# A change to a kernel

A Trainium2 kernel in Tile for eight cores. Each change is traced through the code before it is run; then its result is given, and at the end why.

## The inputs

From the reference program:

~~~python
kernel_name = 'mk_decoder_postln_d1_seqx_r2_db4401'
~~~

The reference program's inputs, by name, type and shape, before any split over the cores:

~~~text
x: bfloat16 [16, 256, 512]
ctx_1024: bfloat16 [16, 256, 512]
L0_attn_ln_gamma: bfloat16 [512]
L0_attn_ln_beta: bfloat16 [512]
L0_attn_Wq: bfloat16 [512, 512]
L0_attn_bq: bfloat16 [512]
L0_attn_Wk: bfloat16 [512, 512]
L0_attn_bk: bfloat16 [512]
L0_attn_Wv: bfloat16 [512, 512]
L0_attn_bv: bfloat16 [512]
L0_attn_Wo: bfloat16 [512, 512]
L0_attn_bo: bfloat16 [512]
L0_xattn_Wq: bfloat16 [512, 1024]
L0_xattn_Wk: bfloat16 [512, 1024]
L0_xattn_Wv: bfloat16 [512, 1024]
L0_xattn_Wo: bfloat16 [1024, 512]
L0_ffn_Wr: bfloat16 [512, 8]
L0_ffn_W1: bfloat16 [8, 512, 2048]
L0_ffn_b1: bfloat16 [8, 2048]
L0_ffn_W2: bfloat16 [8, 2048, 512]
L0_ffn_b2: bfloat16 [8, 512]
~~~

## The kernel

This version passes the check below.

~~~python
import math
import numpy as np
import concourse.bass as bass
import concourse.tile as tile
from concourse import mybir
from concourse.libnrt import CoreAddress, logical_to_physical_core_id
from concourse.replica_groups import get_dma_mask_from_physical
BF = mybir.dt.bfloat16
F32 = mybir.dt.float32
U32 = mybir.dt.uint32
ALU = mybir.AluOpType
ACT = mybir.ActivationFunctionType
P = 128
EPS = 1e-5
def input_shard_spec():
    ax = ("core_a", "core_b", "hbm")
    return {"x": (ax, None, None), "ctx_1024": (ax, None, None)}
def _tables():
    import ml_dtypes
    inv = 1.0 / 10000.0 ** (np.arange(0, 32, 2, dtype=np.float32) / 32.0)
    fr = np.arange(256, dtype=np.float32)[:, None] * inv[None, :].astype(np.float32)
    d = np.arange(P) % 32
    cos = np.cos(fr)[:, d // 2].T
    sin = np.sin(fr)[:, d // 2].T * np.where(d % 2 == 0, -1.0, 1.0)[:, None]
    ident = np.eye(P)
    perm = np.zeros((P, P))
    perm[np.arange(P), np.arange(P) ^ 1] = 1.0
    tab = np.concatenate([ident, perm, cos, cos, sin, sin], axis=1)
    return tab.astype(ml_dtypes.bfloat16)
class Sched:
    BANKS = 8
    def __init__(self):
        self.t = 0.0
        self.busy = {"act": 0.0, "dve": 0.0, "pool": 0.0}
        self.ev = {}
        self.free = []
        self.streams = []
    def pe(self, cost):
        self.t += cost
    def on(self, eng, cost, after=None):
        t = max(self.busy[eng], (self.t if after is None else after) + 0.12) + cost
        self.busy[eng] = t
        return t
    def done(self, t, n=1):
        self.free += [t] * n
    def add(self, gen, prio):
        self.streams.append([prio, gen, 0.0, 0])
        self.streams.sort(key=lambda q: q[0])
        self.step(next(q for q in self.streams if q[1] is gen))
    def step(self, st):
        r = next(st[1], "end")
        if isinstance(r, str):
            self.streams.remove(st)
        else:
            st[2], st[3] = r
    def ready(self, st):
        w = st[2]
        if not isinstance(w, (int, float)):
            w = self.ev.get(w, 1e9)
        if st[3] and len(self.free) >= self.BANKS:
            w = max(w, self.free[st[3] - self.BANKS - 1])
        return w
    def run(self, until=None):
        while self.streams and not (until is not None and until in self.ev):
            rs = [(self.ready(q), q) for q in self.streams]
            go = [q for r, q in rs if r <= self.t + 0.05]
            if not go:
                t = min(r for r, _ in rs)
                assert t < 1e8, [(q[2], q[3]) for q in self.streams]
                self.t = t
                continue
            self.step(go[0])
class K:
    def __init__(self, tc, ins, outs):
        self.tc, self.nc, self.ins, self.out = tc, tc.nc, ins, outs[0]
    def run(self):
        tc, nc = self.tc, self.nc
        from contextlib import ExitStack
        with ExitStack() as st:
            self.c = st.enter_context(tc.sbuf_pool(name="keep", bufs=1))
            self.wp = st.enter_context(tc.sbuf_pool(name="wts", bufs=8))
            self.wk = st.enter_context(tc.sbuf_pool(name="small", bufs=2))
            self.ps = st.enter_context(tc.psum_pool(name="ps", bufs=2))
            nc.scalar.preload_act_table_set("natural_log_exp_and_others")
            st.enter_context(tc.manual_schedule(engines={mybir.EngineType.PE, mybir.EngineType.Activation}))
            with tc.sbuf_pool(name="attn", bufs=1) as self.a:
                S = self.S = Sched()
                S.t = 3.2
                self.load()
                self.prep()
                self.ln1()
                S.add(self.ctx_k(), 5)
                S.add(self.front(), 0)
                S.add(self.chain_b(0), 1)
                S.add(self.chain_b(1), 2)
                S.add(self.ctx_v(), 3)
                S.run(until="exp1")
                S.run(until="routed0")
                S.run(until=("out", 1))
                self.guard()
                nc.scalar.preload_act_table_set("gelu_and_others")
            self.f = st.enter_context(tc.sbuf_pool(name="ffn", bufs=1, reuse_waits="tile"))
            self.every = [[self.f.tile([P, 7, 512], BF, name=f"every{b}{t}") for t in range(2)] for b in range(2)]
            self.cc = st.enter_context(tc.collective(
                replica_groups=[list(range(8))],
                shared_outs=[self.every[b][t][:] for b in range(2) for t in range(2)], sems=4))
            S.add(self.ffn1(0), 3)
            S.run()
            S.add(self.ffn2(0), 0)
            S.run()
            S.add(self.ffn1(1), 0)
            for t in range(2):
                self.finish(0, t)
            S.run()
            nc.scalar.preload_act_table_set("natural_log_exp_and_others")
            S.add(self.ffn2(1), 0)
            S.run()
    def wtile(self):
        return self.wp.tile([P, 4096], BF, name="w", tag="w")
    def load(self):
        nc, c, A, ins = self.nc, self.c, self.a, self.ins
        self.ctx = A.tile([P, 4, 512], BF, name="ctx", tag="cx")
        self.x = A.tile([P, 4, 512], BF, name="x")
        tab = nc.inline_tensor(_tables(), "rope_tab")
        self.pm = c.tile([P, 256], BF, name="pm")
        self.cs = A.tile([P, 1024], BF, name="cs")
        nc.scalar.dma_start(out=self.pm[:], in_=tab[:, 0:256])
        self.ident = self.pm[:, 0:128]
        self.perm = self.pm[:, 128:256]
        self.cos = self.cs[:, 0:512]
        self.sin = self.cs[:, 512:1024]
        for b in range(2):
            nc.sync.dma_start(out=self.ctx[:, 2 * b:2 * b + 2, :], in_=ins["ctx_1024"][b].rearrange("(t p) d -> p t d", p=P))
        self.xWk = [None, None]
        wt = self.wtile()
        wv = wt[:].rearrange("p (h k f) -> p h k f", h=2, k=4)
        for h in range(2):
            nc.sync.dma_start(out=wv[:, h], in_=ins["L0_xattn_Wk"][:, h * 512:(h + 1) * 512].rearrange("(k p) f -> p k f", p=P))
            self.xWk[h] = wv[:, h]
            if h == 0:
                for b in range(2):
                    nc.scalar.dma_start(out=self.x[:, 2 * b:2 * b + 2, :], in_=ins["x"][b].rearrange("(t p) d -> p t d", p=P))
        self.vec = A.tile([24, 128], BF, name="vec")
        for i, n in enumerate(["ln_gamma", "ln_beta", "bq", "bk", "bv"]):
            nc.gpsimd.dma_start(out=self.vec[4 * i:4 * i + 4, :], in_=ins["L0_attn_" + n].rearrange("(k p) -> k p", p=P))
        self.bo = A.tile([1, 512], BF, name="bo")
        def ld(eng, ap, k, name=None):
            t = self.wtile() if name is None else A.tile([P, 4096], BF, name=name)
            v = t[:].rearrange("p (k f) -> p k f", k=k)
            eng.dma_start(out=v, in_=ap.rearrange("(k p) f -> p k f", p=P))
            return v
        t1 = self.wtile()
        t2 = self.wtile()
        a = t1[:].rearrange("p (w k f) -> p w k f", w=2, k=4)
        b = t2[:].rearrange("p (w k f) -> p w k f", w=2, k=4)
        self.Wq, self.Wk, self.Wv = a[:, 0], a[:, 1], b[:, 0]
        self.Wo = A.tile([P, 4, 512], BF, name="Wo")[:]
        for dst, n in ((self.Wq, "Wq"), (self.Wk, "Wk"), (self.Wv, "Wv"), (self.Wo, "Wo")):
            nc.sync.dma_start(out=dst, in_=ins["L0_attn_" + n].rearrange("(k p) f -> p k f", p=P))
            if n == "Wq":
                nc.scalar.dma_start(out=self.cs[:], in_=tab[:, 256:1280])
        nc.gpsimd.dma_start(out=self.bo[:], in_=ins["L0_attn_bo"].rearrange("(o f) -> o f", o=1))
        self.xWv = ld(nc.sync, ins["L0_xattn_Wv"], 4)
        self.xWq = ld(nc.sync, ins["L0_xattn_Wq"], 4, "xWq")
        self.xWo = ld(nc.sync, ins["L0_xattn_Wo"], 8, "xWo")
        self.Wrb = A.tile([P, 4, 8], BF, name="Wrb")
        nc.sync.dma_start(out=self.Wrb[:], in_=ins["L0_ffn_Wr"].rearrange("(k p) e -> p k e", p=P))
        self.b1 = c.tile([8, 2048], BF, name="b1")
        nc.sync.dma_start(out=self.b1[:], in_=ins["L0_ffn_b1"][:, :])
        self.b2 = c.tile([8, 512], BF, name="b2")
        nc.sync.dma_start(out=self.b2[:], in_=ins["L0_ffn_b2"][:, :])
        self.rs, self.xs, self.rt, self.ch, self.tq, self.xqT, self.ao, self.xo = ({} for _ in range(8))
        self.x1T = [A.tile([P, 4, 256], BF, name=f"x1T{b}") for b in range(2)]
        self.x2T = [c.tile([P, 4, 256], BF, name=f"x2T{b}") for b in range(2)]
        self.xr = [[c.tile([P, 512], F32, name=f"xr{b}{t}") for t in range(2)] for b in range(2)]
        self.rec = A.tile([P, 4, 32], F32, name="rec")
        rec = [self.rec[:, i, :].rearrange("p (t h) -> p t h", t=2) for i in range(4)]
        self.rec1, self.rec2 = rec[:2], rec[2:]
        self.safe, self.fixed = False, {}
        self.eps = c.tile([P, 1], F32, name="eps")
        nc.vector.memset(self.eps[:], EPS)
        self.one_r = c.tile([1, P], F32, name="one_r")
        nc.vector.memset(self.one_r[:], 1.0)
        self.one_cb = c.tile([P, 1], BF, name="one_cb")
        nc.vector.memset(self.one_cb[:], 1.0)
        self.one_rb = c.tile([1, P], BF, name="one_rb")
        nc.vector.memset(self.one_rb[:], 1.0)
    def fix(self, name, shape, dt=F32):
        if name not in self.fixed:
            self.fixed[name] = self.c.tile(shape, dt, name=name)
        return self.fixed[name]
    def ln_sums(self, src, mv=None):
        nc = self.nc
        st = self.wk.tile([P, 6], F32, name="st", tag="st", bufs=4)
        mv = self.wk.tile([P, 2], F32, name="mv", tag="mv", bufs=4) if mv is None else mv
        nc.vector.bn_stats(st[:], src)
        nc.vector.bn_aggr(mv[:], st[:])
        return mv
    def ln_rstd(self, mv, rs=None):
        nc = self.nc
        rs = self.wk.tile([P, 2], F32, name="rs", tag="rs", bufs=6) if rs is None else rs
        nc.scalar.activation(rs[:, 0:1], mv[:, 1:2], ACT.Ln, bias=self.eps[:])
        nc.scalar.activation(rs[:, 0:1], rs[:, 0:1], ACT.Exp, scale=-0.5)
        return rs
    def ln_rstd_dve(self, mv, rs=None):
        nc = self.nc
        rs = self.wk.tile([P, 2], F32, name="rs", tag="rs", bufs=6) if rs is None else rs
        w = self.wk.tile([P, 4], F32, name="nw", tag="nw", bufs=4)
        v, h, y = w[:, 0:1], w[:, 1:2], w[:, 2:3]
        I32 = mybir.dt.int32
        nc.vector.tensor_scalar(v, mv[:, 1:2], EPS, None, op0=ALU.add)
        nc.vector.tensor_scalar(w[:, 3:4].bitcast(I32), v.bitcast(I32), 1, None, op0=ALU.arith_shift_right)
        nc.vector.tensor_scalar(y.bitcast(I32), w[:, 3:4].bitcast(I32), -1, 0x5F3759DF, op0=ALU.mult, op1=ALU.add)
        nc.vector.tensor_scalar(h, v, -0.5, None, op0=ALU.mult)
        t = w[:, 3:4]
        for i in range(3):
            nc.vector.scalar_tensor_tensor(t, y, h, y, op0=ALU.mult, op1=ALU.mult)
            nc.vector.scalar_tensor_tensor(rs[:, 0:1] if i == 2 else y, t, 1.5, y, op0=ALU.add, op1=ALU.mult)
        return rs
    def ln_stats(self, src, dve=False):
        mv = self.ln_sums(src)
        return mv, self.ln_rstd_dve(mv) if dve else self.ln_rstd(mv)
    def mm(self, dt=F32, shape=None):
        return self.ps.tile(shape or [P, 512], dt, name="pb", tag="pb", bufs=8)
    def prep(self):
        nc, c, A = self.nc, self.c, self.a
        self.ctxT = A.tile([P, 4, 512], BF, name="ctxT")
        for t in range(4):
            pt = self.mm(BF, [P, 4, 128])
            for k in range(4):
                nc.tensor.transpose(pt[:, k, :], self.ctx[:, t, k * 128:(k + 1) * 128], self.ident)
            nc.scalar.copy(self.ctxT[:, :, t * 128:(t + 1) * 128], pt[:])
    def ln1(self):
        nc, c, A = self.nc, self.c, self.a
        xh = A.tile([P, 4, 512], BF, name="xh", tag="cx")
        for t in range(4):
            mv, rs = self.ln_stats(self.x[:, t, :])
            nc.vector.tensor_scalar(xh[:, t, :], self.x[:, t, :], mv[:, 0:1], rs[:, 0:1], op0=ALU.subtract, op1=ALU.mult)
        self.xh = xh
        self.Wr = c.tile([P, 4, 8], F32, name="Wr")
        nc.gpsimd.tensor_copy(self.Wr[:], self.Wrb[:])
    def front(self):
        nc, A, S = self.nc, self.a, self.S
        yield 12.5, 1
        xh = self.xh
        pv = self.mm(BF, [P, 20])
        nc.tensor.transpose(pv[:], self.vec[0:20, :], self.ident[0:20, 0:20])
        self.col = A.tile([P, 20], F32, name="col")
        nc.vector.tensor_copy(self.col[:], pv[:])
        self.bvc = A.tile([P, 4], BF, name="bvc")
        nc.vector.tensor_copy(self.bvc[:], pv[:, 16:20])
        S.pe(0.1)
        S.done(S.on("dve", 0.2))
        self.xnT = A.tile([P, 4, 512], BF, name="xnT")
        for k in range(4):
            yield 0, 1
            pt = self.mm(BF, [P, 512])
            for t in range(4):
                nc.tensor.transpose(pt[:, t * 128:(t + 1) * 128], xh[:, t, k * 128:(k + 1) * 128], self.ident)
            nc.vector.tensor_scalar(self.xnT[:, k, :], pt[:], self.col[:, k:k + 1], self.col[:, 4 + k:5 + k], op0=ALU.mult, op1=ALU.add)
            S.pe(0.27)
            tx = S.on("dve", 0.6)
            S.done(tx)
        self.qT = [A.tile([P, 512], BF, name=f"qT{m}") for m in range(4)]
        self.kT = [A.tile([P, 512], BF, name=f"kT{m}") for m in range(4)]
        pend = []
        def rope(qb, dst, name):
            p2 = self.mm()
            nc.tensor.matmul(p2[:], lhsT=self.perm, rhs=qb[:], start=True, stop=True)
            t1 = A.tile([P, 512], BF, name="t1", tag="t1", bufs=2)
            nc.gpsimd.tensor_tensor(t1[:], qb[:], self.cos, ALU.mult)
            t2 = A.tile([P, 512], BF, name="t2", tag="t2", bufs=2)
            nc.vector.tensor_tensor(t2[:], p2[:], self.sin, ALU.mult)
            nc.vector.tensor_tensor(dst[:], t1[:], t2[:], ALU.add)
            S.pe(0.26)
            S.done(S.on("dve", 0.6))
            S.ev[name] = S.on("dve", 0.4) + 0.15
        tm = tx
        for m in range(4):
            for W, dst, bc, name in ((self.Wq, self.qT[m], 8, ("q", m)), (self.Wk, self.kT[m], 12, ("k", m))):
                yield tm, 1
                p = self.mm()
                for k in range(4):
                    nc.tensor.matmul(p[:], lhsT=W[:, k, m * 128:(m + 1) * 128], rhs=self.xnT[:, k, :], start=(k == 0), stop=(k == 3))
                qb = A.tile([P, 512], BF, name="qb", tag="qb", bufs=3)
                nc.scalar.activation(qb[:], p[:], ACT.Identity, bias=self.col[:, bc + m:bc + m + 1])
                S.pe(1.05)
                tq = S.on("act", 0.48)
                S.done(tq)
                if pend:
                    yield pend[0][3], 1
                    rope(*pend.pop()[:3])
                pend.append((qb, dst, name, tq))
            if m == 0:
                yield from self.vproj()
        yield pend[0][3], 1
        rope(*pend.pop()[:3])
        yield from self.brow()
    def ctx_k(self):
        nc, A, S = self.nc, self.a, self.S
        self.xkT = [A.tile([P, 512], BF, name=f"xkT{m}") for m in range(8)]
        self.xv = [A.tile([P, 2, 16, 65], BF, name=f"xv{b}") for b in range(2)]
        for m in range(8):
            yield 6.3, 1
            p = self.mm()
            for k in range(4):
                nc.tensor.matmul(p[:], lhsT=self.xWk[m // 4][:, k, (m % 4) * 128:(m % 4 + 1) * 128], rhs=self.ctxT[:, k, :], start=(k == 0), stop=(k == 3))
            nc.scalar.copy(self.xkT[m][:], p[:])
            S.pe(1.2)
            S.done(S.on("act", 0.48))
        for b in range(2):
            nc.gpsimd.memset(self.xv[b][:, :, :, 64:65], 1.0)
        S.ev["xk"] = S.t + 0.7
    def ctx_v(self):
        nc, S = self.nc, self.S
        yield "xk", 1
        for t in range(4):
            for h in range(2):
                yield 19.5, 1
                p = self.mm()
                for k in range(4):
                    nc.tensor.matmul(p[:], lhsT=self.ctxT[:, k, t * 128:(t + 1) * 128], rhs=self.xWv[:, k, h * 512:(h + 1) * 512], start=(k == 0), stop=(k == 3))
                nc.vector.tensor_copy(self.xv[t // 2][:, t % 2, h * 8:(h + 1) * 8, 0:64], p[:].rearrange("p (h d) -> p h d", h=8))
                S.pe(1.05)
                tx = S.on("dve", 0.6)
                S.done(tx)
            if t % 2:
                S.ev["xv", t // 2] = tx
    def vproj(self):
        nc, A, S = self.nc, self.a, self.S
        self.v = [A.tile([P, 16, 33], BF, name=f"v{t}") for t in range(4)]
        for t in range(4):
            nc.gpsimd.memset(self.v[t][:, :, 32:33], 1.0)
        for t in range(4):
            yield 0, 1
            p = self.mm()
            for k in range(4):
                nc.tensor.matmul(p[:], lhsT=self.xnT[:, k, t * 128:(t + 1) * 128], rhs=self.Wv[:, k, :], start=(k == 0), stop=(k == 3))
            nc.scalar.copy(self.v[t][:, :, 0:32], p[:].rearrange("p (h d) -> p h d", h=16))
            S.pe(1.05)
            tx = S.on("act", 0.48)
            S.done(tx)
            S.ev["v", t] = tx
    def brow(self):
        nc, A, S = self.nc, self.a, self.S
        yield 0, 1
        pb = self.mm()
        for k in range(4):
            nc.tensor.matmul(pb[0:1, :], lhsT=self.bvc[:, k:k + 1], rhs=self.Wo[:, k, :], start=(k == 0), stop=(k == 3))
        br = self.br = A.tile([1, 512], F32, name="br")
        nc.vector.tensor_tensor(br[:], pb[0:1, :], self.bo[:], ALU.add)
        S.pe(1.05)
        tx = S.on("dve", 0.6)
        S.done(tx)
        yield tx, 1
        pbb = self.mm()
        nc.tensor.matmul(pbb[:], lhsT=self.one_r[:], rhs=br[:], start=True, stop=True)
        S.pe(0.9)
        for t in range(4):
            nc.vector.scalar_tensor_tensor(self.xr[t // 2][t % 2][:], self.x[:, t, :], 2.0, pbb[:], op0=ALU.mult, op1=ALU.add)
            tx = S.on("dve", 0.66)
        S.done(tx)
    def chain_b(self, b):
        S = self.S
        yield from self.attn(b)
        yield from self.ln(b, "x1", self.x1T[b])
        yield from self.xq(b)
        yield from self.xattn(b)
        S.ev["out", b] = S.t
        yield from self.ln(b, "x2", self.x2T[b])
        yield from self.route(b)
    def attn(self, b):
        nc, A, S = self.nc, self.a, self.S
        sc_ = 1.0 / math.sqrt(32.0)
        o = b * 256
        ao = [A.tile([P, 2, 256], BF, name=f"ao{b}{i}") for i in range(2)]
        rec = self.rec1[b]
        es, aoT = {}, {}
        def S_(i):
            m, pr = i // 2, i % 2
            if self.safe:
                e = A.tile([P, 2, 512], BF, name="e", tag="e", bufs=5)
                for j in range(2):
                    r = pr * 64 + 32 * j
                    self.safe_e(e[:, j, :], self.qT[m][r:r + 32, o:o + 256], self.kT[m][r:r + 32, o:o + 256], r, 32, sc_, False,
                                {(0, 0): 0, (0, 1): 128, (1, 1): 256})
                es[i] = e, 0.0
                return
            s = [self.ps.tile([P, 512], F32, name="pb", tag="pb", bufs=8) for _ in range(2)]
            for kb in range(2):
                for j in range(2):
                    r = pr * 64 + 32 * j
                    n0 = 128 * kb
                    nc.tensor.matmul(s[j][:, kb * 256:kb * 256 + 256 - n0],
                                     lhsT=self.kT[m][r:r + 32, o + kb * 128:o + kb * 128 + 128],
                                     rhs=self.qT[m][r:r + 32, o + n0:o + 256],
                                     start=True, stop=True, tile_position=(r, 0))
            e = A.tile([P, 2, 512], BF, name="e", tag="e", bufs=5)
            S.pe(0.35)
            for j in range(2):
                nc.scalar.activation(e[:, j, 0:384], s[j][:, 0:384], ACT.Exp, scale=sc_)
                tx = S.on("act", 0.372)
            S.done(tx, 2)
            d = e[:].rearrange("p j (c q) -> p j c q", c=2)[:, :, :, 0:128]
            nc.gpsimd.affine_select(d, d, pattern=[[0, 2], [0, 2], [1, 128]], compare_op=ALU.is_ge, fill=0.0, base=0, channel_multiplier=-1)
            es[i] = e, S.on("pool", 0.56, tx)
        def AV(m):
            av = self.ps.tile([P, 2, 4, 33], F32, name="pb", tag="pb", bufs=8)
            for g in range(4):
                e, j = es[2 * m + g // 2][0], g % 2
                h = m * 4 + g
                nc.tensor.matmul(av[:, 0, g, :], lhsT=e[:, j, 0:128], rhs=self.v[2 * b][:, h, :], start=True, stop=True)
                nc.tensor.matmul(av[:, 1, g, :], lhsT=e[:, j, 128:256], rhs=self.v[2 * b][:, h, :], start=True, stop=False)
                nc.tensor.matmul(av[:, 1, g, :], lhsT=e[:, j, 256:384], rhs=self.v[2 * b + 1][:, h, :], start=False, stop=True)
            rc = rec[:, :, m * 4:m * 4 + 4]
            nc.vector.reciprocal(rc, av[:, :, :, 32])
            nc.vector.tensor_tensor(ao[m // 2][:, :, m % 2 * 128:m % 2 * 128 + 128].rearrange("p t (h d) -> p t h d", h=4),
                                    av[:, :, :, 0:32], rc.unsqueeze(3).to_broadcast([P, 2, 4, 32]), ALU.mult)
            S.pe(0.33)
            S.on("dve", 0.15)
            tx = S.on("dve", 0.36)
            S.done(tx)
            return tx
        def T(i):
            pt = self.mm(BF, [P, 2, 2, 128])
            for t in range(2):
                for k in range(2):
                    nc.tensor.transpose(pt[:, t, k, :], ao[i][:, t, k * 128:(k + 1) * 128], self.ident)
            aoT[i] = A.tile([P, 2, 2, 128], BF, name="aoT", tag="aoT", bufs=4)
            nc.vector.tensor_copy(aoT[i][:], pt[:])
            S.pe(0.27)
            tx = S.on("dve", 0.6)
            S.done(tx)
            return tx
        yield ("v", 2 * b + 1), 0
        for m in range(4):
            yield ("q", m), 0
            yield ("k", m), 2
            S_(2 * m)
            yield 0, 2
            S_(2 * m + 1)
            if m:
                yield es[2 * m - 1][1], 1
                tx = AV(m - 1)
                if m == 3:
                    yield tx, 1
                    T(0)
        yield es[7][1], 1
        tx = AV(3)
        yield tx, 1
        tx = T(1)
        for t in range(2):
            yield tx, 1
            p = self.mm()
            for k in range(4):
                nc.tensor.matmul(p[:], lhsT=aoT[k // 2][:, t, k % 2, :], rhs=self.Wo[:, k, :], start=(k == 0), stop=(k == 3))
            S.pe(1.05)
            self.add(b, t, p)
    def add(self, b, t, p):
        nc, S = self.nc, self.S
        xf, rs = self.xr[b][t], self.rs.get((b, t))
        if rs is None:
            nc.vector.tensor_tensor(xf[:], p[:], xf[:], ALU.add)
        else:
            nc.vector.scalar_tensor_tensor(xf[:], xf[:], rs[:, 0:1], p[:], op0=ALU.mult, op1=ALU.add)
        S.done(S.on("dve", 0.66))
        self.tq[b, t] = self.ln_sums(xf[:], self.fix(f"mv{b}{t}", [P, 2])), S.on("dve", 0.75)
    def ln(self, b, name, xT):
        nc, S = self.nc, self.S
        out = []
        late = name == "x2" and b == 1
        for t in range(2):
            mv, tx = self.tq[b, t]
            yield tx, 0
            if late:
                rs = self.ln_rstd_dve(mv, self.fix(f"rs{name}{b}{t}", [P, 2]))
                ta = S.on("dve", 1.3, tx)
            else:
                rs = self.ln_rstd(mv, self.fix(f"rs{name}{b}{t}", [P, 2]))
                ta = S.on("act", 0.5, tx)
            self.rs[b, t] = rs
            xb = self.wk.tile([P, 512], BF, name="xb", tag="xb", bufs=4)
            xf = self.xr[b][t]
            nc.vector.tensor_scalar(xb[:], xf[:], mv[:, 0:1], rs[:, 0:1], op0=ALU.subtract, op1=ALU.mult)
            td = S.on("dve", 0.4, ta) + (3.0 if late else 0.0)
            out.append((xb, td))
        self.xs[b] = out[0][0], out[1][0]
        self.xst = td
        for t in range(2):
            xb, td = out[t]
            yield td, 1
            pt = self.mm(BF, [P, 4, 128])
            for k in range(4):
                nc.tensor.transpose(pt[:, k, :], xb[:, k * 128:(k + 1) * 128], self.ident)
            nc.vector.tensor_copy(xT[:, :, t * 128:(t + 1) * 128], pt[:])
            S.pe(0.27)
            tx = S.on("dve", 0.6)
            S.done(tx)
        S.ev[name, b] = tx
    def xq(self, b):
        nc, A, S = self.nc, self.a, self.S
        xqT = self.xqT[b] = [A.tile([P, 2, 256], BF, name=f"xqT{b}{i}") for i in range(4)]
        for m2 in range(4):
            yield ("x1", b), 1
            p = self.mm(F32, [P, 2, 256])
            for j in range(2):
                m = 2 * m2 + j
                for k in range(4):
                    nc.tensor.matmul(p[:, j, :], lhsT=self.xWq[:, k, m * 128:(m + 1) * 128], rhs=self.x1T[b][:, k, :], start=(k == 0), stop=(k == 3))
            nc.vector.tensor_copy(xqT[m2][:], p[:])
            S.pe(1.05)
            tx = S.on("dve", 0.6)
            S.done(tx)
            S.ev["xq", b, m2] = tx
    def xattn(self, b):
        nc, A, S = self.nc, self.a, self.S
        o = b * 256
        xo = A.tile([P, 2, 2, 512], BF, name="xo", tag=("xnT", "ctxT")[b])
        xo = [xo[:, i] for i in range(2)]
        rec = self.rec2[b]
        es, xoT = {}, {}
        def S_(m):
            if self.safe:
                e = A.tile([P, 2, 512], BF, name="e", tag="e", bufs=5)
                for j in range(2):
                    r = 64 * j
                    self.safe_e(e[:, j, :], self.xqT[b][m // 2][r:r + 64, m % 2, :], self.xkT[m][r:r + 64, o:o + 256], r, 64, 0.125, True,
                                {(kb, t): kb * 256 + t * 128 for kb in range(2) for t in range(2)})
                es[m] = e, 0.0
                return
            s = [self.ps.tile([P, 512], F32, name="pb", tag="pb", bufs=8) for _ in range(2)]
            for kb in range(2):
                for j in range(2):
                    r = 64 * j
                    nc.tensor.matmul(s[j][:, kb * 256:kb * 256 + 256],
                                     lhsT=self.xkT[m][r:r + 64, o + kb * 128:o + kb * 128 + 128],
                                     rhs=self.xqT[b][m // 2][r:r + 64, m % 2, :],
                                     start=True, stop=True, tile_position=(r, 0))
            S.pe(0.4)
            e = A.tile([P, 2, 512], BF, name="e", tag="e", bufs=5)
            for j in range(2):
                nc.scalar.activation(e[:, j, :], s[j][:], ACT.Exp, scale=0.125)
                tx = S.on("act", 0.48)
            S.done(tx, 2)
            nc.gpsimd.affine_select(e[:, :, 128:256], e[:, :, 128:256], pattern=[[0, 2], [-1, 128]], compare_op=ALU.is_ge, fill=0.0, base=0, channel_multiplier=1)
            nc.gpsimd.affine_select(e[:, :, 256:384], e[:, :, 256:384], pattern=[[0, 2], [1, 128]], compare_op=ALU.is_ge, fill=0.0, base=0, channel_multiplier=-1)
            es[m] = e, S.on("pool", 0.65, tx)
        def AV(m):
            e = es[m][0]
            av = self.ps.tile([P, 2, 2, 65], F32, name="pb", tag="pb", bufs=8)
            for j in range(2):
                for t in range(2):
                    for kb in range(2):
                        nc.tensor.matmul(av[:, t, j, :], lhsT=e[:, j, kb * 256 + t * 128:kb * 256 + t * 128 + 128], rhs=self.xv[b][:, kb, 2 * m + j, :], start=(kb == 0), stop=(kb == 1))
            rc = rec[:, :, 2 * m:2 * m + 2]
            nc.vector.reciprocal(rc, av[:, :, :, 64])
            nc.vector.tensor_tensor(xo[m // 4][:, :, m % 4 * 128:m % 4 * 128 + 128].rearrange("p t (h d) -> p t h d", h=2),
                                    av[:, :, :, 0:64], rc.unsqueeze(3).to_broadcast([P, 2, 2, 64]), ALU.mult)
            S.pe(0.28)
            S.on("dve", 0.15)
            tx = S.on("dve", 0.36)
            S.done(tx)
            return tx
        def T(i):
            pt = self.mm(BF, [P, 2, 4, 128])
            for t in range(2):
                for k in range(4):
                    nc.tensor.transpose(pt[:, t, k, :], xo[i][:, t, k * 128:(k + 1) * 128], self.ident)
            xoT[i] = A.tile([P, 2, 4, 128], BF, name="xoT", tag="xoT", bufs=3)
            nc.vector.tensor_copy(xoT[i][:], pt[:])
            S.pe(0.52)
            tx = S.on("dve", 1.1)
            S.done(tx)
            return tx
        yield ("xv", b), 0
        for m in range(8):
            yield ("xq", b, m // 2), 2
            S_(m)
            if m > 1:
                yield es[m - 2][1], 1
                tx = AV(m - 2)
                if m == 5:
                    yield tx, 1
                    T(0)
        for m in (6, 7):
            yield es[m][1], 1
            tx = AV(m)
        S.ev[f"exp{b}"] = S.t
        if b == 1 and not self.safe:
            self.flag()
        yield tx, 1
        tx = T(1)
        for t in range(2):
            yield tx, 1
            p = self.mm()
            for k in range(8):
                nc.tensor.matmul(p[:], lhsT=xoT[k // 4][:, t, k % 4, :], rhs=self.xWo[:, k, :], start=(k == 0), stop=(k == 7))
            S.pe(2.1)
            self.add(b, t, p)
            if b == 1 and t == 1 and not self.safe:
                self.okp = self.mm(F32, [P, 2])
                nc.tensor.matmul(self.okp[0:1, 0:1], lhsT=self.fixed["flagb"][:], rhs=self.one_cb[:], start=True, stop=True)
    def flag(self):
        nc = self.nc
        f = self.fix("flag", [P, 4])
        fb = self.fix("flagb", [P, 1], BF)
        X = mybir.AxisListType.XY
        nc.vector.tensor_reduce(f[:, 0:1], self.rec[:], X, ALU.min)
        nc.vector.tensor_reduce(f[:, 1:2], self.rec[:], X, ALU.max)
        nc.vector.tensor_scalar(f[:, 2:3], f[:, 0:1], 1e-30, None, op0=ALU.is_gt)
        nc.vector.scalar_tensor_tensor(fb[:], f[:, 1:2], 1e30, f[:, 2:3], op0=ALU.is_lt, op1=ALU.mult)
    def guard(self):
        nc, S = self.nc, self.S
        ok = self.fix("ok", [1, 1], mybir.dt.int32)
        nc.vector.tensor_copy(ok[:], self.okp[0:1, 0:1])
        cnt = nc.values_load(ok[0:1, 0:1], min_val=0, max_val=P)
        with self.tc.If(cnt < P):
            self.safe, self.S = True, Sched()
            pbb = self.mm()
            nc.tensor.matmul(pbb[:], lhsT=self.one_r[:], rhs=self.br[:], start=True, stop=True)
            for t in range(4):
                nc.vector.scalar_tensor_tensor(self.xr[t // 2][t % 2][:], self.x[:, t, :], 2.0, pbb[:], op0=ALU.mult, op1=ALU.add)
            self.rs = {}
            for b in range(2):
                for g in (self.attn(b), self.ln(b, "x1", self.x1T[b]), self.xq(b), self.xattn(b)):
                    for _ in g:
                        pass
            for g in (self.ln(0, "x2", self.x2T[0]), self.route(0)):
                for _ in g:
                    pass
            self.safe, self.S = False, S
    def safe_e(self, e, q, k, r, n, scale, window, place):
        nc, A = self.nc, self.a
        for t in range(2):
            p = self.mm(F32, [P, 256])
            nc.tensor.matmul(p[:], lhsT=q[:, t * 128:t * 128 + 128], rhs=k, start=True, stop=True, tile_position=(r, 0))
            sb = A.tile([P, 256], F32, name="sb", tag="t1", bufs=2)
            nc.vector.tensor_copy(sb[:], p[:])
            if window:
                for sg in (1, -1):
                    nc.gpsimd.affine_select(sb[:], sb[:], pattern=[[-sg, 256]], compare_op=ALU.is_ge, fill=-3e38, base=128 + sg * t * 128, channel_multiplier=sg)
            else:
                nc.gpsimd.affine_select(sb[:], sb[:], pattern=[[-1, 256]], compare_op=ALU.is_ge, fill=-3e38, base=t * 128, channel_multiplier=1)
            mx = A.tile([P, 2], F32, name="mx", tag="mx")
            nc.vector.tensor_reduce(mx[:, 0:1], sb[:], mybir.AxisListType.X, ALU.max)
            nc.vector.tensor_scalar(sb[:], sb[:], mx[:, 0:1], None, op0=ALU.subtract)
            eb = A.tile([P, 256], BF, name="eb", tag="qb", bufs=3)
            nc.scalar.activation(eb[:], sb[:], ACT.Exp, scale=scale)
            pt = self.mm(BF, [P, 2, 128])
            for kb in range(2):
                nc.tensor.transpose(pt[:, kb, :], eb[:, kb * 128:kb * 128 + 128], self.ident)
            for kb in range(2):
                if (kb, t) in place:
                    c = place[kb, t]
                    nc.vector.tensor_copy(e[:, c:c + 128], pt[:, kb, :])
    def route(self, b):
        nc, wk, S = self.nc, self.wk, self.S
        slack = 1.5 * b
        yield self.xst, 1
        pp = self.mm(F32, [P, 4])
        for k in range(4):
            for t in range(2):
                nc.tensor.matmul(pp[:, k:k + 1], lhsT=self.xs[b][t][:, k * 128:(k + 1) * 128], rhs=self.one_cb[:], start=(t == 0), stop=(t == 1))
        pool = wk.tile([P, 4], F32, name="pool", tag="pool")
        nc.vector.tensor_scalar(pool[:], pp[:], 1.0 / 256.0, None, op0=ALU.mult)
        S.pe(0.45)
        tx = S.on("dve", 0.1)
        S.done(tx)
        yield tx + 0.1 + slack, 1
        pl = self.mm(F32, [1, 8])
        for k in range(4):
            nc.tensor.matmul(pl[:], lhsT=pool[:, k:k + 1], rhs=self.Wr[:, k, :], start=(k == 0), stop=(k == 3))
        lg = wk.tile([1, 8], F32, name="lg", tag="lg")
        nc.vector.tensor_copy(lg[:], pl[:])
        top = wk.tile([1, 8], F32, name="top", tag="top")
        idx = wk.tile([1, 8], U32, name="idx", tag="idx")
        nc.vector.max(top[:], lg[:])
        nc.vector.max_index(idx[:], top[:], lg[:])
        w = wk.tile([1, 4], F32, name="w01", tag="w01")
        nc.vector.tensor_tensor(w[:, 2:3], top[:, 1:2], top[:, 0:1], ALU.subtract)
        if b == 0:
            nc.scalar.activation(w[:, 3:4], w[:, 2:3], ACT.Exp)
            nc.vector.tensor_scalar(w[:, 2:3], w[:, 3:4], 1.0, None, op0=ALU.add)
            nc.vector.reciprocal(w[:, 0:1], w[:, 2:3])
            nc.vector.tensor_tensor(w[:, 1:2], w[:, 3:4], w[:, 0:1], ALU.mult)
        else:
            nc.scalar.activation(w[:, 3:4], w[:, 2:3], ACT.Tanh, scale=0.5)
            nc.vector.tensor_scalar(w[:, 0:1], w[:, 3:4], -0.5, 0.5, op0=ALU.mult, op1=ALU.add)
            nc.vector.tensor_scalar(w[:, 1:2], w[:, 3:4], 0.5, 0.5, op0=ALU.mult, op1=ALU.add)
        oh = wk.tile([1, 3, 8], BF, name="oh", tag="oh")
        wr = wk.tile([1, 2, 8], F32, name="wr", tag="wr")
        for j in range(2):
            nc.vector.tensor_scalar(oh[:, j, :], lg[:], top[:, j:j + 1], None, op0=ALU.is_equal)
            nc.vector.tensor_scalar(wr[:, j, :], lg[:], top[:, j:j + 1], w[:, j:j + 1], op0=ALU.is_equal, op1=ALU.mult)
        nc.vector.tensor_tensor(oh[:, 2, :], wr[:, 0, :], wr[:, 1, :], ALU.add)
        S.pe(0.4)
        tx = S.on("dve", 0.15)
        S.done(tx)
        yield tx + 2.6 + slack, 1
        p8 = self.mm(F32, [8, 2 + 128])
        for j in range(2):
            nc.tensor.matmul(p8[:, j:j + 1], lhsT=oh[:, j, :], rhs=self.one_rb[:, 0:1], start=True, stop=True)
        nc.tensor.matmul(p8[:, 2:130], lhsT=oh[:, 2, :], rhs=self.one_rb[:], start=True, stop=True)
        o8 = wk.tile([8, 130], BF, name="o8", tag="o8")
        nc.vector.tensor_copy(o8[:], p8[:])
        S.pe(0.2)
        tx = S.on("dve", 0.2)
        S.done(tx)
        yield tx + slack, 1
        pb1 = self.mm(F32, [P, 16, 2])
        for f in range(16):
            nc.tensor.matmul(pb1[:, f, :], lhsT=self.b1[:, f * 128:(f + 1) * 128], rhs=o8[:, 0:2], start=True, stop=True)
        b1s = self.fix(f"b1s{b}", [P, 16, 2])
        nc.vector.tensor_copy(b1s[:], pb1[:])
        S.pe(0.45)
        tx = S.on("dve", 0.15)
        S.done(tx)
        yield tx + slack, 1
        pw = self.mm(F32, [P, 2])
        nc.tensor.matmul(pw[:], lhsT=self.one_r[:], rhs=w[:, 0:2], start=True, stop=True)
        wb = self.fix(f"wb{b}", [P, 2])
        nc.vector.tensor_copy(wb[:], pw[:])
        S.pe(0.2)
        tx = S.on("dve", 0.1)
        S.done(tx)
        yield tx + slack, 1
        pb2 = self.mm()
        nc.tensor.matmul(pb2[:], lhsT=o8[:, 2:130], rhs=self.b2[:], start=True, stop=True)
        for t in range(2):
            xf = self.xr[b][t]
            nc.vector.scalar_tensor_tensor(xf[:], xf[:], self.rs[b, t][:, 0:1], pb2[:], op0=ALU.mult, op1=ALU.add)
            tx = S.on("dve", 0.6)
        S.pe(0.26)
        S.done(tx)
        self.rt[b] = (idx, b1s, wb)
        self.load_ffn(b)
        S.ev[f"routed{b}"] = S.t
        S.ev[f"W{b}"] = S.t + 5.0
    def load_ffn(self, b):
        nc = self.nc
        idx, b1s, wb = self.rt[b]
        es = [nc.sync.value_load(idx[0:1, j:j + 1], min_val=0, max_val=7) for j in range(2)]
        ch = self.ch.get(b)
        if ch is None:
            ws = [self.wtile() if b == 0 or i > 5 else self.f.tile([P, 4096], BF, name="w2", tag="w2", bufs=6) for i in range(8)]
            ch = [[[ws[4 * i + 2 * j + h][:].rearrange("p (k f) -> p k f", k=(4, 8)[i]) for h in range(2)] for i in range(2)] for j in range(2)]
        for i, (name, k) in enumerate((("L0_ffn_W1", 4), ("L0_ffn_W2", 8))):
            for j in range(2):
                for h in range(2):
                    v = ch[j][i][h]
                    src = self.ins[name][bass.ds(es[j], 1)]
                    src = src[:, :, h * 1024:(h + 1) * 1024] if i == 0 else src[:, h * 1024:(h + 1) * 1024, :]
                    nc.sync.dma_start(out=v, in_=src.rearrange("e (k p) f -> p (e k) f", p=P))
        self.ch[b] = ch
    def ffn1(self, b):
        nc, S = self.nc, self.S
        self.hT = getattr(self, "hT", {})
        if b == 0:
            yield max(S.ev["exp1"], S.ev["W0"]), 0
        for j in range(2):
            w1 = self.ch[b][j][0]
            h = self.hT[b, j] = self.f.tile([P, 16, 256], BF, name="hT", tag="hT", bufs=4)
            for f2 in range(8):
                yield 0, 1
                s = self.ps.tile([P, 2, 256], F32, name="pb", tag="pb", bufs=8)
                for i in range(2):
                    f = 2 * f2 + i
                    for k in range(4):
                        nc.tensor.matmul(s[:, i, :], lhsT=w1[f // 8][:, k, (f % 8) * 128:(f % 8) * 128 + 128], rhs=self.x2T[b][:, k, :], start=(k == 0), stop=(k == 3))
                S.pe(1.05)
                for i in range(2):
                    f = 2 * f2 + i
                    nc.scalar.activation(h[:, f, :], s[:, i, :], ACT.Gelu, bias=self.rt[b][1][:, f, j:j + 1])
                    tx = S.on("act", 0.27)
                S.done(tx)
    def ffn2(self, b):
        nc, S = self.nc, self.S
        wb = self.rt[b][2]
        ps = {}
        def part(j, t, fs):
            w2 = self.ch[b][j][1]
            if fs[0] == 0:
                ps[t] = self.ps.tile([P, 512], F32, name="pb", tag="pb", bufs=8)
            for f in fs:
                nc.tensor.matmul(ps[t][:], lhsT=self.hT[b, j][:, f, t * 128:(t + 1) * 128], rhs=w2[f // 8][:, f % 8, :], start=(f == 0), stop=(f == 15))
            if fs[-1] == 15:
                acc = self.xr[b][t]
                nc.vector.scalar_tensor_tensor(acc[:], ps[t][:], wb[:, j:j + 1], acc[:], op0=ALU.mult, op1=ALU.add)
                if b == 1 and j == 1:
                    self.finish(1, t)
        if b == 0:
            for j in range(2):
                for h in range(2):
                    for t in range(2):
                        part(j, t, range(8 * h, 8 * h + 8))
        else:
            for t in range(2):
                for j in range(2):
                    part(j, t, range(16))
        S.pe(16.8)
        yield 0, 0
    def finish(self, b, t):
        nc = self.nc
        acc = self.xr[b][t]
        mv, rs = self.ln_stats(acc[:], dve=b == 0)
        y = self.f.tile([P, 512], BF, name="y", tag="y", bufs=4)
        nc.vector.tensor_scalar(y[:], acc[:], mv[:, 0:1], rs[:, 0:1], op0=ALU.subtract, op1=ALU.mult)
        ev = self.every[b][t]
        sem = self.cc.sems[2 * b + t]
        o = self.out.rearrange("(r b) (t p) f -> b t p r f", b=2, p=P)[b, t]
        for arm in self.tc.SwitchCoreId([mybir.EngineType.Pool, mybir.EngineType.SP], n=128):
            rank = arm.logical % 8
            phys = [logical_to_physical_core_id(arm.logical - rank + r, arm.node_id_4) for r in range(8)]
            masks = [get_dma_mask_from_physical(p, phys[0]) for p in phys]
            if rank:
                to = CoreAddress.from_physical(phys[0])
                self.cc.remote_dma(ev[:, rank - 1, :], y[:], remote_sem=sem, pid=to.pnc, routing_id=to.rid, dma_engine_mask=masks[rank])
            else:
                self.cc.wait_entry_barrier(synchronizes=[])
                self.cc.wait_inc(sem, sum(m.bit_count() for m in masks[1:]), acquire=[ev[:]])
                nc.sync.dma_start(out=o[:, 0], in_=y[:])
                nc.sync.dma_start(out=o[:, 1:8], in_=ev[:])
def kernel(tc, ins, outs):
    K(tc, ins, outs).run()
~~~

## The check

Each version is built for the chip and then run in the instruction-level simulator with its race detector on. The run must end, and the outputs must be finite and agree with the reference within bounds. A version can fail by a data race, a semaphore race, a deadlock, NaN or inf, wrong values, a read of memory that it has not written, or a refusal by the build. The simulator fills memory that was never written with NaN and refuses most reads of bytes that still belong to an earlier tile. Tile gives a tile its slot at its first write; tiles of one tag take their slots in the order in which the code first writes them, while other ready work may be reordered; a deadlock over slots is found when the kernel is built.

## Change 1, to the kernel above

~~~diff
--- before.py
+++ after.py
@@ -70,14 +70,41 @@
                 self.t = t
                 continue
             self.step(go[0])
+class Cached:
+    def __init__(self, pool):
+        self.pool, self.seen = pool, {}
+    def tile(self, shape, dt, name):
+        if name not in self.seen:
+            self.seen[name] = self.pool.tile(shape, dt, name=name)
+        return self.seen[name]
+class Arena:
+    def __init__(self, tiles):
+        self.room, self.seen = [[t, 0] for t in tiles], {}
+    def cut(self, n):
+        for r in self.room:
+            if r[1] + n <= 4096:
+                r[1] += n
+                return r[0][:, r[1] - n:r[1]]
+        raise AssertionError(n)
+    def tile(self, shape, dt, name, tag=None, bufs=1):
+        m = int(np.prod(shape[1:]))
+        n = m * (2 if dt == F32 else 1)
+        bufs = {"e": 4, "xoT": 2, "aoT": 2}.get(tag, bufs)
+        slots = self.seen.setdefault(tag or name, [])
+        slots.append(self.cut(n + (-n) % 16) if len(slots) < bufs else slots.pop(0))
+        v = slots[-1][0:shape[0], 0:n]
+        v = v.bitcast(F32) if dt == F32 else v
+        ax = "abcd"[:len(shape) - 1]
+        return v.rearrange(f"p ({' '.join(ax)}) -> p {' '.join(ax)}", **dict(zip(ax, shape[1:]))) if len(shape) > 2 else v
 class K:
     def __init__(self, tc, ins, outs):
         self.tc, self.nc, self.ins, self.out = tc, tc.nc, ins, outs[0]
+        self.safe, self.ch = False, {}
     def run(self):
         tc, nc = self.tc, self.nc
         from contextlib import ExitStack
         with ExitStack() as st:
-            self.c = st.enter_context(tc.sbuf_pool(name="keep", bufs=1))
+            self.c = Cached(st.enter_context(tc.sbuf_pool(name="keep", bufs=1)))
             self.wp = st.enter_context(tc.sbuf_pool(name="wts", bufs=8))
             self.wk = st.enter_context(tc.sbuf_pool(name="small", bufs=2))
             self.ps = st.enter_context(tc.psum_pool(name="ps", bufs=2))
@@ -94,34 +121,64 @@
                 S.add(self.chain_b(0), 1)
                 S.add(self.chain_b(1), 2)
                 S.add(self.ctx_v(), 3)
-                S.run(until="exp1")
-                S.run(until="routed0")
-                S.run(until=("out", 1))
-                self.guard()
-                nc.scalar.preload_act_table_set("gelu_and_others")
+                S.run()
             self.f = st.enter_context(tc.sbuf_pool(name="ffn", bufs=1, reuse_waits="tile"))
             self.every = [[self.f.tile([P, 7, 512], BF, name=f"every{b}{t}") for t in range(2)] for b in range(2)]
             self.cc = st.enter_context(tc.collective(
                 replica_groups=[list(range(8))],
                 shared_outs=[self.every[b][t][:] for b in range(2) for t in range(2)], sems=4))
-            S.add(self.ffn1(0), 3)
-            S.run()
-            S.add(self.ffn2(0), 0)
-            S.run()
-            S.add(self.ffn1(1), 0)
-            for t in range(2):
-                self.finish(0, t)
-            S.run()
-            nc.scalar.preload_act_table_set("natural_log_exp_and_others")
-            S.add(self.ffn2(1), 0)
-            S.run()
+            cnt = nc.values_load(self.c.seen["ok"][0:1, 0:1], min_val=0, max_val=P)
+            with tc.If(cnt < P, preferred_fallthrough_block=False) as bad:
+                self.redo()
+                self.rest()
+            with bad.Else():
+                self.rest()
+    def rest(self):
+        nc = self.nc
+        nc.scalar.preload_act_table_set("gelu_and_others")
+        S = self.S = Sched()
+        self.ch.pop(1, None)
+        S.add(self.tail_b1(), 2)
+        S.add(self.ffn1(0), 3)
+        S.run()
+        S.add(self.ffn2(0), 0)
+        S.run()
+        S.add(self.ffn1(1), 0)
+        for t in range(2):
+            self.finish(0, t)
+        S.run()
+        nc.scalar.preload_act_table_set("natural_log_exp_and_others")
+        S.add(self.ffn2(1), 0)
+        S.run()
+    def tail_b1(self):
+        for t in range(2):
+            self.tq[1, t] = self.tq[1, t][0], 1.5 + t
+        yield from self.ln(1, "x2", self.x2T[1])
+        yield from self.route(1)
+    def redo(self):
+        tiles = [t for e in self.ch[0] for w in e for t in w]
+        tiles = [t.rearrange("p k f -> p (k f)") for t in tiles]
+        tiles += [self.f.tile([P, 4096], BF, name="w2", tag="w2", bufs=6)[:] for _ in range(6)]
+        tiles += [self.f.tile([P, 16, 256], BF, name="hT", tag="hT", bufs=4)[:].rearrange("p k f -> p (k f)") for _ in range(4)]
+        self.a, self.safe, self.S = Arena(tiles), True, Sched()
+        self.load()
+        self.prep()
+        self.ln1()
+        for g in (self.ctx_k(), self.front(), self.ctx_v(), self.chain_b(0), self.chain_b(1)):
+            for _ in g:
+                pass
+        self.safe = False
     def wtile(self):
+        if self.safe:
+            return self.a.tile([P, 4096], BF, name="w", tag="w", bufs=4)
         return self.wp.tile([P, 4096], BF, name="w", tag="w")
     def load(self):
         nc, c, A, ins = self.nc, self.c, self.a, self.ins
         self.ctx = A.tile([P, 4, 512], BF, name="ctx", tag="cx")
         self.x = A.tile([P, 4, 512], BF, name="x")
-        tab = nc.inline_tensor(_tables(), "rope_tab")
+        if not self.safe:
+            self.tab = nc.inline_tensor(_tables(), "rope_tab")
+        tab = self.tab
         self.pm = c.tile([P, 256], BF, name="pm")
         self.cs = A.tile([P, 1024], BF, name="cs")
         nc.scalar.dma_start(out=self.pm[:], in_=tab[:, 0:256])
@@ -154,7 +211,7 @@
         a = t1[:].rearrange("p (w k f) -> p w k f", w=2, k=4)
         b = t2[:].rearrange("p (w k f) -> p w k f", w=2, k=4)
         self.Wq, self.Wk, self.Wv = a[:, 0], a[:, 1], b[:, 0]
-        self.Wo = A.tile([P, 4, 512], BF, name="Wo")[:]
+        self.Wo = b[:, 1]
         for dst, n in ((self.Wq, "Wq"), (self.Wk, "Wk"), (self.Wv, "Wv"), (self.Wo, "Wo")):
             nc.sync.dma_start(out=dst, in_=ins["L0_attn_" + n].rearrange("(k p) f -> p k f", p=P))
             if n == "Wq":
@@ -169,14 +226,13 @@
         nc.sync.dma_start(out=self.b1[:], in_=ins["L0_ffn_b1"][:, :])
         self.b2 = c.tile([8, 512], BF, name="b2")
         nc.sync.dma_start(out=self.b2[:], in_=ins["L0_ffn_b2"][:, :])
-        self.rs, self.xs, self.rt, self.ch, self.tq, self.xqT, self.ao, self.xo = ({} for _ in range(8))
+        self.rs, self.xs, self.rt, self.tq, self.xqT = ({} for _ in range(5))
         self.x1T = [A.tile([P, 4, 256], BF, name=f"x1T{b}") for b in range(2)]
         self.x2T = [c.tile([P, 4, 256], BF, name=f"x2T{b}") for b in range(2)]
         self.xr = [[c.tile([P, 512], F32, name=f"xr{b}{t}") for t in range(2)] for b in range(2)]
         self.rec = A.tile([P, 4, 32], F32, name="rec")
         rec = [self.rec[:, i, :].rearrange("p (t h) -> p t h", t=2) for i in range(4)]
         self.rec1, self.rec2 = rec[:2], rec[2:]
-        self.safe, self.fixed = False, {}
         self.eps = c.tile([P, 1], F32, name="eps")
         nc.vector.memset(self.eps[:], EPS)
         self.one_r = c.tile([1, P], F32, name="one_r")
@@ -186,9 +242,7 @@
         self.one_rb = c.tile([1, P], BF, name="one_rb")
         nc.vector.memset(self.one_rb[:], 1.0)
     def fix(self, name, shape, dt=F32):
-        if name not in self.fixed:
-            self.fixed[name] = self.c.tile(shape, dt, name=name)
-        return self.fixed[name]
+        return self.c.tile(shape, dt, name=name)
     def ln_sums(self, src, mv=None):
         nc = self.nc
         st = self.wk.tile([P, 6], F32, name="st", tag="st", bufs=4)
@@ -366,9 +420,9 @@
         yield from self.ln(b, "x1", self.x1T[b])
         yield from self.xq(b)
         yield from self.xattn(b)
-        S.ev["out", b] = S.t
-        yield from self.ln(b, "x2", self.x2T[b])
-        yield from self.route(b)
+        if b == 0:
+            yield from self.ln(b, "x2", self.x2T[b])
+            yield from self.route(b)
     def attn(self, b):
         nc, A, S = self.nc, self.a, self.S
         sc_ = 1.0 / math.sqrt(32.0)
@@ -597,9 +651,11 @@
                 nc.tensor.matmul(p[:], lhsT=xoT[k // 4][:, t, k % 4, :], rhs=self.xWo[:, k, :], start=(k == 0), stop=(k == 7))
             S.pe(2.1)
             self.add(b, t, p)
-            if b == 1 and t == 1 and not self.safe:
+            if b == 1 and t == 0 and not self.safe:
                 self.okp = self.mm(F32, [P, 2])
-                nc.tensor.matmul(self.okp[0:1, 0:1], lhsT=self.fixed["flagb"][:], rhs=self.one_cb[:], start=True, stop=True)
+                nc.tensor.matmul(self.okp[0:1, 0:1], lhsT=self.c.seen["flagb"][:], rhs=self.one_cb[:], start=True, stop=True)
+                nc.vector.tensor_copy(self.fix("ok", [1, 1], mybir.dt.int32)[:], self.okp[0:1, 0:1])
+                S.done(S.on("dve", 0.2))
     def flag(self):
         nc = self.nc
         f = self.fix("flag", [P, 4])
@@ -609,26 +665,6 @@
         nc.vector.tensor_reduce(f[:, 1:2], self.rec[:], X, ALU.max)
         nc.vector.tensor_scalar(f[:, 2:3], f[:, 0:1], 1e-30, None, op0=ALU.is_gt)
         nc.vector.scalar_tensor_tensor(fb[:], f[:, 1:2], 1e30, f[:, 2:3], op0=ALU.is_lt, op1=ALU.mult)
-    def guard(self):
-        nc, S = self.nc, self.S
-        ok = self.fix("ok", [1, 1], mybir.dt.int32)
-        nc.vector.tensor_copy(ok[:], self.okp[0:1, 0:1])
-        cnt = nc.values_load(ok[0:1, 0:1], min_val=0, max_val=P)
-        with self.tc.If(cnt < P):
-            self.safe, self.S = True, Sched()
-            pbb = self.mm()
-            nc.tensor.matmul(pbb[:], lhsT=self.one_r[:], rhs=self.br[:], start=True, stop=True)
-            for t in range(4):
-                nc.vector.scalar_tensor_tensor(self.xr[t // 2][t % 2][:], self.x[:, t, :], 2.0, pbb[:], op0=ALU.mult, op1=ALU.add)
-            self.rs = {}
-            for b in range(2):
-                for g in (self.attn(b), self.ln(b, "x1", self.x1T[b]), self.xq(b), self.xattn(b)):
-                    for _ in g:
-                        pass
-            for g in (self.ln(0, "x2", self.x2T[0]), self.route(0)):
-                for _ in g:
-                    pass
-            self.safe, self.S = False, S
     def safe_e(self, e, q, k, r, n, scale, window, place):
         nc, A = self.nc, self.a
         for t in range(2):
@@ -756,7 +792,7 @@
         nc, S = self.nc, self.S
         self.hT = getattr(self, "hT", {})
         if b == 0:
-            yield max(S.ev["exp1"], S.ev["W0"]), 0
+            yield 0, 0
         for j in range(2):
             w1 = self.ch[b][j][0]
             h = self.hT[b, j] = self.f.tile([P, 16, 256], BF, name="hT", tag="hT", bufs=4)
~~~

### Trace

1. The hunks in order.
   - New `Cached`: tiles of pool `keep` stored by name.
   - New `Arena`: carves 4096-element tiles into views.
   - `run`: the prefix ends after `S.run()`. An If/Else on `ok` then traces `redo(); rest()` in one arm and `rest()` in the other.
   - `rest`: b1 tail, both FFNs, `finish`.
   - `redo`: recomputes all attention in an arena made of the eight `ch[0]` tiles, six `w2` and four `hT`.
   - `wtile`: serves from the arena when `safe`.
   - `load`: keeps `tab`, and `Wo` moves to `b[:, 1]` of the third `w` tile.
   - `fix`: goes through `Cached`.
   - `chain_b`: only b=0 runs `x2` and `route`.
   - `xattn`: `okp` and `ok` move to t=0.
   - `guard` is removed.
   - `ffn1`: first yield becomes `0, 0`.

2. `Cached`. Does a second `load()` make new `keep` tiles? `tile` returns `self.seen[name]`, so `pm`, `b1`, `x2T`, `xr` and `Wr` keep their bytes. The names are distinct (`mv{b}{t}`, `rsx1..`, `rsx2..`, `b1s`, `wb`, `flag`, `flagb`, `ok`). Closed.

3. `Wo`. `t2` has 4096 elements viewed as `w=2, k=4, f=512`. `b[:, 0]` is `Wv` and `b[:, 1]` is the unused half of 2048. The `Wo` DMA writes it before attention, and `self.Wo[:, k, :]` still has the right shape. It extends the life of `t2` to the last output projection of `attn(1)`.

4. Slots of tag `w` in the prefix: eight. `xWk`, `t1`, `t2` and `xWv` take four. `load_ffn(0)` first writes eight more, in the order W1 (ws[0..3]) then W2 (ws[4..7]). The first four take the free slots and the last four wait for the early tiles. Can `t2` block for ever? Its last readers are PE matmuls of `attn(1)`, which need nothing from the waiting SP queue, since all earlier loads precede it there. No cycle. When the prefix ends all eight slots belong to `ch[0]`.

5. `ok`. `flag()` runs before `yield tx, 1; tx = T(1)`, so `flagb` is written before the matmul. `okp[0:1, 0:1]` is 1×1 in PSUM and VectorE copies it to int32, a 4-byte output in SBUF. `okp` takes an eighth-rotating bank behind `p`, whose reader `add` is already queued on DVE. `values_load` reads `ok` after the copy. Closed.

6. Does `rec` have its last values at `flag`? `AV(6)` and `AV(7)` of b=1 precede `if b == 1 and not self.safe: self.flag()`. Chain b=0 has priority 1 and could in principle lag, but the code before the change used the same point after `exp1`. The min and max read DVE-written bytes. An unwritten b=0 portion would need chain 0 behind chain 1, which its priority works against.

7. Arena room: 18 × 4096 = 73728 elements. The large takers are `w` 16384, `xWq`+`xWo` 8192, `xkT` 4096, `xv` 4160, `xqT` 4096, `e` 4096, `qT`+`kT` 4096, `ctx`, `x`, `ctxT`, `xnT` 2048 each, `ao`, `xoT`, `x1T` 2048 each, `v` 2112. With the rest this is roughly 62000. It fits. Rotation of `e` with four: `AV(m-1)` runs with es 2m-2..2m+1 live, exactly four.

8. Order inside `redo`: `chain_b(0)` then `chain_b(1)`. `chain_b(0)` ends in `route(0)`, hence `load_ffn(0)`, whose `ch.get(0)` returns the very tiles that are arena entries 0..7. Those DMAs overwrite `x`, `w` and others before `chain_b(1)` reads its operands from there. The values of b=1 would be wrong if this arm ran. It runs only when some reciprocal leaves (1e-30, 1e30), which ordinary inputs do not cause. So this fault stays hidden on the common path.

9. `rest` is traced twice. Python state: `ch.pop(1, None)` gives each arm its own b1 tiles. `tq[1, t]`, `rs`, `b1s` and `wb` are `keep` tiles, and `ch[0]` is the same set in both arms. `Sched` is new, so `ffn1(0)` no longer reads `ev["exp1"]`. Its generator starts at 0 and `tail_b1` at 1.5 and 2.5. Closed for the order.

10. Slots of tag `w` in the first arm. In `load_ffn(1)`, `self.wtile() if b == 0 or i > 5` makes ws[6] and ws[7] with `safe` False, two more tiles of tag `w`. All eight slots are held by `ch[0]`. Who still accesses those? In the first arm `ffn1(0)` reads `self.ch[0][j][0]` and `ffn2(0)` reads `self.ch[0][j][1]`. In the Else arm the second `rest()` traces the same reads, of the same eight tiles, again. Releases are made one per tile and depend on all accessors, so none of the eight can be released before the Else arm.

11. Test of the cycle. The first arm's DMA into ws[6] needs a slot, the slot needs a release, the release needs the Else reads, and the Else block comes after the first arm as a unit. Before the change `ch[0]` was read once, so ws[6] and ws[7] took the slots of W1 after `ffn1(0)`. Now that release point has moved past the block. Only a per-arm release would close this, and no printed line supplies one.

12. Other tags. `w2`: six in `redo`, last accessed there; six in each `rest`, last accessed in that arm. `hT`: four, then four plus four, all within an arm. `y` has four tiles per arm in four slots. None crosses the arms.

13. `finish` in both arms repeats `remote_dma`, `wait_entry_barrier` and `wait_inc`. Each core executes one arm, so each semaphore gets its increments once. How the collective object counts over two arms is not printed.

14. Weighing. The arena overwrite in step 8 is real but off the executed path. The slot cycle of steps 10 and 11 stands at build, before anything runs, unless releases are made per branch. The forecast is a deadlock over the `w` slots, with a pass possible if the two arms are accounted for separately.

Verdict before the run: it deadlocks (chance of passing: 41 in 100).

### Result

The version deadlocked.

~~~text
concourse.bass_interp.DeadlockException: Deadlock detected!
Tile w_4917 (needed by I-4925, InstDMACopy from kernel.py::789) is waiting for a slot of tag 'w' (without tag= or offset=, a tile's tag is its name) of pool 'wts' (bufs=8); all of that tag's slots are held by w_1554, w_1555, w_1556, w_1557, w_1558, w_1559, w_1560, w_1561.
If the tiles on a line above must be live at the same time, raise bufs= for their tag or give some of them another tag.
Core 0, ins I-4926, InstDMACopy from kernel.py::789 deadlocked waiting for instruction I-4925, InstDMACopy from kernel.py::789 to start in instruction I-4926
Core 0, ins I-5587, InstMatmult from kernel.py::821 deadlocked waiting for instruction I-4925, InstDMACopy from kernel.py::789 to complete in instruction I-5587
Core 0, ins I-5588, InstMatmult from kernel.py::821 deadlocked waiting for instruction I-4925, InstDMACopy from kernel.py::789 to complete in instruction I-5588
Core 0, ins I-5588, InstMatmult from kernel.py::821 deadlocked waiting for instruction I-5587, InstMatmult from kernel.py::821 to start in instruction I-5588
Core 0, ins I-5589, InstMatmult from kernel.py::821 deadlocked waiting for instruction I-5588, InstMatmult from kernel.py::821 to start in instruction I-5589
Core 0, ins I-5591, InstMatmult from kernel.py::821 deadlocked waiting for instruction I-5590, InstMatmult from /
~~~

## Trying a fix

Steps 10 and 11 found it: `w_4917` is `ws[6]` of the first arm, and `w_1554` to `w_1561` are `ch[0]`, still read under `Else`. Reusing two spent W1 tiles directly needs no slot, provided `load_ffn(1)` is traced after `ffn1(0)`. Step 8's overwrite needs the chains swapped.

~~~diff
--- before.py
+++ after.py
@@ -142,4 +142,5 @@
         S.add(self.ffn1(0), 3)
         S.run()
+        self.load_ffn(1)
         S.add(self.ffn2(0), 0)
         S.run()
@@ -165,5 +166,5 @@
         self.prep()
         self.ln1()
-        for g in (self.ctx_k(), self.front(), self.ctx_v(), self.chain_b(0), self.chain_b(1)):
+        for g in (self.ctx_k(), self.front(), self.ctx_v(), self.chain_b(1), self.chain_b(0)):
             for _ in g:
                 pass
@@ -770,5 +771,6 @@
         S.done(tx)
         self.rt[b] = (idx, b1s, wb)
-        self.load_ffn(b)
+        if b == 0:
+            self.load_ffn(b)
         S.ev[f"routed{b}"] = S.t
         S.ev[f"W{b}"] = S.t + 5.0
@@ -779,5 +781,5 @@
         ch = self.ch.get(b)
         if ch is None:
-            ws = [self.wtile() if b == 0 or i > 5 else self.f.tile([P, 4096], BF, name="w2", tag="w2", bufs=6) for i in range(8)]
+            ws = [self.wtile() if b == 0 else self.ch[0][0][0][i - 6].rearrange("p k f -> p (k f)") if i > 5 else self.f.tile([P, 4096], BF, name="w2", tag="w2", bufs=6) for i in range(8)]
             ch = [[[ws[4 * i + 2 * j + h][:].rearrange("p (k f) -> p k f", k=(4, 8)[i]) for h in range(2)] for i in range(2)] for j in range(2)]
         for i, (name, k) in enumerate((("L0_ffn_W1", 4), ("L0_ffn_W2", 8))):
~~~

Inside the arms no tile of tag `w` is allocated any more, so the eight slots can stay with `ch[0]` until the end. Each write into a W1 tile follows that arm's `ffn1(0)` reads and precedes `ffn2(1)`. SBUF use is unchanged. The risk is how dependencies are kept over the two arms, since `Else` reads tiles that the first arm rewrites, and a hidden fault in the doubled collective. A pass is more likely than not. Chance of passing: 70 in 100.

The patched version passed the check.

The run confirms that the check passes with no `w` slot asked for in the arms; the patched version was not run on a chip. The patch cures the fault and keeps the change. The cause's "provided `load_ffn(1)` is traced after `ffn1(0)`" asks too much: the `j=0` reads suffice. "needs the chains swapped" is false: loading `ch[0]` after both chains would also do. No run tested the swap alone.

## Why change 1 failed

Deciding rule: a slot is free only after every traced access to its tile, in the other arm too. The code and the message together show this. The unchanged kernel has the same `wtile` expression, but it traced the FFN once, so W1 slots came free after `ffn1(0)`.

On a chip. The build stops while the instructions are being ordered, so no program exists and nothing reaches a chip.

The trace in hindsight. Steps 10 and 11 decided it, with the real cause. Step 11 is false in "Only a per-arm release would close this": the patched version passes by writing into two W1 tiles of `ch[0]`, with no such release. Step 7 is false in "With the rest this is roughly 62000": the listed items already sum to 61568 elements, and the rest (`cs`, `aoT`, `qb`, `t1`, `t2`, `bo`, `br`, `rec` and small ones) adds 7664, giving 69232, still under 73728.

Steps 11 and 14 left open whether releases are counted per arm, a guess about the builder; the result settles that they are not. Step 13's count over two arms is unprinted; it is settled that arms may announce their own totals.

Step 8's second fault is real in the code: the arena pieces that `chain_b(0)` reloads hold `Wo`, `xWq` and `xWo`, which `chain_b(1)` reads. The patched version runs `chain_b(1)` first, so that the reload comes last. The pass does not prove this hunk, because ordinary inputs are not expected to enter that arm.

To carry over. When code is traced into both arms of an If, list tiles written before it that either arm or later code still accesses, and check that no tile of the same tag made in either arm needs one of their slots.
